# A change to a kernel

A Trainium2 kernel in Tile. Each change is traced through the code before it is run; then its result is given, and at the end why.

## The inputs

From the reference program:

~~~python
kernel_name = 'mk_recurrent_d1_jaxref_r4_5720d6'
~~~

The reference program's inputs, by name, type and shape:

~~~text
L0_attn_x: float32 [2, 2048, 256]
L0_attn_Ws: float32 [16, 256]
L0_attn_bs: float32 [16]
L0_attn_Wi: float32 [16, 256]
L0_attn_bi: float32 [16]
L0_attn_Wo: float32 [256, 16]
L0_attn_bo: float32 [256]
L0_attn_Wg: float32 [256, 256]
L0_attn_bg: float32 [256]
L0_attn_ln_w: float32 [256]
L0_attn_ln_b: float32 [256]
L0_attn_A: float32 [16, 16]
L0_ffn_input_ids: int32 [2, 128]
L0_ffn_gate_w: float32 [16, 256]
L0_ffn_gate_b: float32 [16]
L0_ffn_w13: float32 [16, 256, 256]
L0_ffn_w2: float32 [16, 256, 128]
L0_ffn_w13_s: float32 [256, 256]
L0_ffn_w2_s: float32 [256, 128]
~~~

## The kernel

This version passes the check below.

~~~python
from contextlib import ExitStack
import concourse.bass as bass
import concourse.tile as tile
from concourse import mybir
from concourse.masks import make_identity, make_upper_triangular
from concourse._compat import with_exitstack
F32 = mybir.dt.float32
F16 = mybir.dt.float16
I32 = mybir.dt.int32
U32 = mybir.dt.uint32
AF = mybir.ActivationFunctionType
ALU = mybir.AluOpType
AX = mybir.AxisListType
LN_EPS = 1e-5
TOPK = 4
ROUTE_SCALE = 2.5
WARM = (8, 1)
KEEP = 8
PACES = (0.5, 0.6, 0.55)
NPACE = (0.5, 0.9)
FPACE = (0.9, 0.8)
RPACE = (0.8, 0.4)
LATER = 2
SPACE = 0.5
RSQRT_GUESS = 1597463007.0
@with_exitstack
def kernel_body(
    ctx: ExitStack,
    tc: tile.TileContext,
    x: bass.AP,
    WsT: bass.AP,
    bs: bass.AP,
    WiT: bass.AP,
    bi: bass.AP,
    WoT: bass.AP,
    bo: bass.AP,
    WgT: bass.AP,
    bg: bass.AP,
    ln_w: bass.AP,
    ln_b: bass.AP,
    AT: bass.AP,
    gwT: bass.AP,
    gb: bass.AP,
    w13T: bass.AP,
    w2T: bass.AP,
    w13sT: bass.AP,
    w2sT: bass.AP,
    out: bass.AP,
):
    nc = tc.nc
    B, S, D = x.shape
    N = AT.shape[0]
    E = gwT.shape[1]
    I = w2T.shape[1]
    P = 128
    NC = D // P
    NG = 4
    J = B * S // (NG * P)
    L = 32
    LATE = 12
    CH = P * J // L
    T = 2 * P
    STARTS = (0, J, 20, 28)
    JT = [b - a for a, b in zip(STARTS, STARTS[1:] + (NG * J,))]
    RP = [jt * P for jt in JT]
    NT = [jt * TOPK + E for jt in JT]
    MT = [40, 56, 42, 24]
    PARTS = range(len(JT))
    JM, NM = max(JT), max(NT)
    FETCH = (7, 9, 0, 1)
    ONE = N
    assert B == 2 and NC == 2 and I == P and J == 8 and N == 16 and max(RP) <= 4096
    const = ctx.enter_context(tc.tile_pool(name="const", bufs=1))
    keep = ctx.enter_context(tc.tile_pool(name="keep", bufs=4))
    work = ctx.enter_context(tc.tile_pool(name="work", bufs=2))
    small = ctx.enter_context(tc.tile_pool(name="small", bufs=1))
    ps_gu = ctx.enter_context(tc.tile_pool(name="ps_gu", bufs=2, space=bass.MemoryType.PSUM))
    ps_y = ctx.enter_context(tc.tile_pool(name="ps_y", bufs=2, space=bass.MemoryType.PSUM))
    ps_t = ctx.enter_context(tc.tile_pool(name="ps_t", bufs=2, space=bass.MemoryType.PSUM))
    ps_r = ctx.enter_context(tc.tile_pool(name="ps_r", bufs=1, space=bass.MemoryType.PSUM))
    ps_b = ctx.enter_context(tc.tile_pool(name="ps_b", bufs=1, space=bass.MemoryType.PSUM))
    dram = ctx.enter_context(tc.tile_pool(name="dram", bufs=1, space=bass.MemoryType.DRAM))
    ctx.enter_context(tc.manual_schedule())
    def quarter(t, g):
        half = S // 2
        return t[g // 2, (g % 2) * half : (g % 2 + 1) * half, :].rearrange("(p j) d -> p j d", j=J)
    def place(g, j):
        i = g * J + j
        h = max(h for h in PARTS if STARTS[h] <= i)
        return h, i - STARTS[h]
    def within(g, j0, j1):
        while j0 < j1:
            h, at = place(g, j0)
            j2 = min(j1, j0 + JT[h] - at)
            yield h, at, j0, j2
            j0 = j2
    xs, ys, scattered = {}, {}, {}
    for h in PARTS:
        xs[h] = dram.tile([(NT[h] + E) * P, D], F32, tag=f"xs{h}", name=f"xs_{h}")
        ys[h] = dram.tile([NT[h] * P, D], F32, tag=f"ys{h}", name=f"ys_{h}")
        scattered[h] = []
    def pair_of(rows, t):
        return rows.rearrange("(t p) d -> p t d", p=P)[:, t : t + 2, :]
    def one_of(rows, t):
        return rows[t * P : (t + 1) * P, :]
    xn = {}
    def home(shape, name, *keys):
        at = PLACES[keys]
        return keep.tile(shape, F32, tag=f"big{at}", name=name, bufs=1)
    PLACES = {("xn", g): g for g in range(NG)}
    PLACES.update({("xnT", g): NG + g for g in range(NG)})
    PLACES.update({("gate", 0): 2 * NG, ("gate", 1): NG, ("gate", 2): NG + 1, ("gate", 3): NG + 2})
    PLACES.update({("oh", h): 2 * NG + 1 for h in PARTS})
    def load_x(g):
        xn[g] = home([P, J, D], f"xn_{g}", "xn", g)
        for j in range(0, J, 2):
            nc.sync.dma_start(out=xn[g][:, j : j + 2, :], in_=quarter(x, g)[:, j : j + 2, :])
    warm = const.tile([P, 1], F32, name="warm")
    nc.vector.memset(warm, 0.0)
    nc.scalar.activation(warm, warm, AF.Silu)
    load_x(0)
    gw = const.tile([P, NC, E], F32, name="gw")
    nc.scalar.dma_start(out=gw, in_=gwT.rearrange("(c p) e -> p c e", p=P))
    gbb = const.tile([P, E], F32, name="gbb")
    nc.scalar.dma_start(out=gbb, in_=gb.broadcast_to([P, E]))
    lnw = const.tile([P, NC, 1], F32, name="lnw")
    nc.scalar.dma_start(out=lnw, in_=ln_w.rearrange("(c p) o -> p c o", p=P))
    wsw = const.tile([P, NC, N], F32, name="wsw")
    nc.scalar.dma_start(out=wsw, in_=WsT.rearrange("(c p) n -> p c n", p=P))
    wiw = const.tile([P, NC, N], F32, name="wiw")
    nc.scalar.dma_start(out=wiw, in_=WiT.rearrange("(c p) n -> p c n", p=P))
    lnb = const.tile([P, NC, 1], F32, name="lnb")
    nc.scalar.dma_start(out=lnb, in_=ln_b.rearrange("(c p) o -> p c o", p=P))
    wg = const.tile([P, NC, D], F32, name="wg")
    nc.scalar.dma_start(out=wg, in_=WgT.rearrange("(c p) e -> p c e", p=P))
    brow = work.tile([1, D + 2 * N], F32, tag="yt", name="brow")
    nc.scalar.dma_start(out=brow[:, 0:D], in_=bg)
    nc.scalar.dma_start(out=brow[:, D : D + N], in_=bs)
    nc.scalar.dma_start(out=brow[:, D + N : D + 2 * N], in_=bi)
    gin = const.tile([P, NC, E + N], F32, name="gin")
    ident = const.tile([P, P], F32, name="ident")
    make_identity(nc, ident)
    ones = const.tile([P, P], F32, name="ones")
    nc.gpsimd.memset(ones, 1.0)
    iota_e = const.tile([P, E, JM], F16, name="iota_e")
    nc.gpsimd.iota(iota_e, pattern=[[1, E], [0, JM]], base=0, channel_multiplier=0,
                   allow_small_or_imprecise_dtypes=True)
    iota_p = const.tile([P, 1], F32, name="iota_p")
    nc.gpsimd.iota(iota_p, pattern=[[1, 1]], base=0, channel_multiplier=1,
                   allow_small_or_imprecise_dtypes=True)
    before = const.tile([P, P], F32, name="before")
    make_upper_triangular(nc, before, diag=False)
    going = {}
    for n in sorted(set(JT)):
        going[n] = const.tile([P, E, n], F16, name=f"going_{n}")
        nc.gpsimd.memset(going[n], 1.0)
        nc.gpsimd.memset(going[n][:, :, 0:1], 0.0)
    u_tok = const.tile([P, J, NG, 32], F32, name="u_tok")
    nc.gpsimd.memset(u_tok, 0.0)
    nc.gpsimd.memset(u_tok[:, :, :, ONE : ONE + 1], 40.0)
    a_bd = const.tile([P, P], F32, name="a_bd")
    nc.gpsimd.memset(a_bd, 0.0)
    h_in = const.tile([P, CH], F32, name="h_in")
    nc.gpsimd.memset(h_in, 0.0)
    tick = const.tile([1, 1], F32, name="tick")
    bcat = const.tile([P, D + N], F32, name="bcat")
    w13s = const.tile([P, NC, 2 * I], F32, name="w13s")
    w2s = const.tile([P, D], F32, name="w2s")
    w13 = const.tile([P, E, NC, 2 * I], F32, name="w13")
    w2 = const.tile([P, E, D], F32, name="w2")
    wob = const.tile([P, D], F32, name="wob")
    def load_shared():
        nc.sync.dma_start(out=w13s, in_=w13sT.rearrange("(c p) f -> p c f", p=P))
        nc.sync.dma_start(out=w2s, in_=w2sT)
    def load_experts():
        for e in range(0, E, 4):
            for c in range(NC):
                nc.sync.dma_start(
                    out=w13[:, e : e + 4, c, :],
                    in_=w13T[e : e + 4, c * P : (c + 1) * P, :].rearrange("e p f -> p e f"),
                )
            nc.sync.dma_start(
                out=w2[:, e : e + 4, :], in_=w2T[e : e + 4].rearrange("e p f -> p e f")
            )
    def load_others():
        for g in range(NG):
            nc.sync.dma_start(out=a_bd[32 * g : 32 * g + N, 32 * g : 32 * g + N], in_=AT)
            nc.sync.dma_start(out=wob[32 * g : 32 * g + N, :], in_=WoT)
            nc.sync.dma_start(out=wob[32 * g + ONE : 32 * g + ONE + 1, :], in_=bo)
    def input_weights():
        nc.vector.tensor_copy(gin[:, :, 0:E], gw)
        nc.vector.tensor_add(wsw, wsw, wiw)
        for c in range(NC):
            nc.vector.tensor_scalar_mul(gin[:, c, E : E + N], wsw[:, c, :], lnw[:, c, :])
    def weights():
        nc.vector.tensor_add(brow[:, D : D + N], brow[:, D : D + N], brow[:, D + N : D + 2 * N])
        lnb_r = work.tile([P, NC, P], F32, tag="yt", name="lnb_r")
        for c in range(NC):
            nc.scalar.activation(lnb_r[:, c, :], ones, AF.Copy, scale=lnb[:, c, :])
        yield 0.6
        pb = ps_t.tile([P, 512], F32, tag="xt", name="pb")
        for rhs, w, at in ((wg, D, 0), (wsw, N, D)):
            for c in range(NC):
                nc.tensor.matmul(
                    pb[:, at : at + w], lhsT=lnb_r[:, c, :], rhs=rhs[:, c, :],
                    start=(c == 0), stop=False,
                )
            nc.tensor.matmul(
                pb[:, at : at + w], lhsT=ones[0:1, :], rhs=brow[:, at : at + w],
                start=False, stop=True,
            )
        nc.scalar.copy(bcat, pb[:, 0 : D + N])
        for c in range(NC):
            nc.scalar.activation(wg[:, c, :], wg[:, c, :], AF.Copy, scale=lnw[:, c, :])
        yield 1.0
    gate, hhs, sc, rs2, xnT = {}, {}, {}, {}, {}
    def rsqrt(rs, v, h):
        bits = small.tile(list(v.shape), I32, tag="bits", name="bits")
        t = small.tile(list(v.shape), F32, tag="t", name="t")
        nc.vector.tensor_single_scalar(bits, v.bitcast(I32), 1, op=ALU.logical_shift_right)
        nc.vector.tensor_scalar_mul(h, v, -0.5)
        nc.vector.tensor_scalar(rs.bitcast(I32), bits, -1.0, RSQRT_GUESS, ALU.mult, ALU.add)
        for _ in range(3):
            yield 0.5
            nc.vector.tensor_mul(t, rs, rs)
            nc.vector.tensor_mul(t, t, h)
            nc.vector.scalar_tensor_tensor(rs, t, 1.5, rs, ALU.add, ALU.mult)
        yield 0.2
    def norms(segs, hurry=False):
        tiles = [(g, j) for g, j0, j1 in segs for j in range(j0, j1)]
        n, name = len(tiles), "_".join(f"{g}{j0}" for g, j0, _ in segs)
        st = small.tile([P, n, 6], F32, tag="st", name=f"st_{name}")
        mv = small.tile([P, n, 2], F32, tag="mv", name=f"mv_{name}")
        for i, (g, j) in enumerate(tiles):
            nc.vector.bn_stats(st[:, i, :], xn[g][:, j, :])
            nc.vector.bn_aggr(mv[:, i, :], st[:, i, :])
            if i % 2:
                yield 1.1
        v = small.tile([P, 2, n], F32, tag="v", name=f"v_{name}")
        h = small.tile([P, 2, n], F32, tag="h", name=f"h_{name}")
        rs = small.tile([P, 2, n], F32, tag="rs", name=f"rs_{name}", bufs=4)
        i = 0
        for g, j0, j1 in segs:
            rs2[g, j0, j1] = rs[:, 1, i : i + j1 - j0]
            for j in range(j0, j1):
                rs2[g, j] = rs[:, 1, i : i + 1]
                i += 1
        def second():
            nc.vector.reciprocal(v[:, 1, :], v[:, 0, :])
            nc.vector.tensor_mul(v[:, 1, :], v[:, 1, :], mv[:, :, 1])
            nc.vector.tensor_scalar_add(v[:, 1, :], v[:, 1, :], LN_EPS)
        nc.vector.tensor_scalar_add(v[:, 0, :], mv[:, :, 1], LN_EPS)
        if hurry:
            yield from rsqrt(rs[:, 0, :], v[:, 0, :], h[:, 0, :])
        else:
            second()
            yield from rsqrt(rs, v, h)
            shift = small.tile([P, n], F32, tag="shift", name=f"shift_{name}")
            nc.vector.scalar_tensor_tensor(
                shift, mv[:, :, 0], -1.0, rs[:, 0, :], ALU.mult, ALU.mult
            )
        for i, (g, j) in enumerate(tiles):
            if hurry or i % 2:
                nc.vector.tensor_scalar(
                    xn[g][:, j, :], xn[g][:, j, :], mv[:, i, 0:1], rs[:, 0, i : i + 1],
                    ALU.subtract, ALU.mult,
                )
            else:
                nc.scalar.activation(
                    xn[g][:, j, :], xn[g][:, j, :], AF.Identity,
                    bias=shift[:, i : i + 1], scale=rs[:, 0, i : i + 1],
                )
            if i % 2:
                yield 0.7
        if hurry:
            input_weights()
            second()
            yield from rsqrt(rs[:, 1, :], v[:, 1, :], h[:, 1, :])
    def turn_x(g, jj):
        pt = ps_t.tile([P, NC, T], F32, tag="xt", name=f"pt_{g}_{jj}")
        for c in range(NC):
            for b in range(2):
                nc.tensor.transpose(
                    pt[:, c, b * P : (b + 1) * P], xn[g][:, jj + b, c * P : (c + 1) * P], ident
                )
        nc.scalar.copy(xnT[g][:, jj // 2], pt)
    def scores_of(h, at, n):
        if h not in sc:
            sc[h] = small.tile([P, JT[h], E], F32, tag=f"sc{h}", name=f"sc_{h}")
        return sc[h][:, at : at + n, :]
    inputs_of = {}
    def front(g, j0=0, j1=J):
        pg = ps_b.tile([P, J, E + N], F32, tag="tab", name=f"pg_{g}_{j0}")
        if g not in xnT:
            xnT[g] = home([P, J // 2, NC, T], f"xnT_{g}", "xnT", g)
        turn_x(g, j0)
        yield 0.5
        if g == 0:
            for jj in range(j0, j1, 2):
                if jj + 2 < j1:
                    turn_x(g, jj + 2)
                    yield 0.5
                for b in range(2):
                    for c in range(NC):
                        nc.tensor.matmul(
                            pg[:, jj + b, :], lhsT=xnT[g][:, jj // 2, c, b * P : (b + 1) * P],
                            rhs=gin[:, c, :], start=(c == 0), stop=(c == NC - 1),
                        )
                yield 0.4
            got = pg.rearrange("p (q b) n -> p q b n", b=2)
        else:
            for jj in range(j0 + 2, j1, 2):
                turn_x(g, jj)
                yield 0.5
            W = E + N
            up = pg.rearrange("p j n -> p (j n)")
            for c in range(NC):
                for q in range(J // 2):
                    nc.tensor.matmul(
                        up[q * W : (q + 1) * W, :], lhsT=gin[:, c, :], rhs=xnT[g][:, q, c, :],
                        start=(c == 0), stop=(c == NC - 1),
                    )
            sT = work.tile([P, 2, P], F32, tag="hh", name=f"sT_{g}")
            nc.scalar.copy(sT, up.rearrange("p (b t) -> p b t", b=2))
            yield 1.0
            ps = ps_t.tile([P, 2, J // 2, W], F32, tag="xt", name=f"ps_{g}")
            for b in range(2):
                nc.tensor.transpose(ps[:, b].rearrange("p q n -> p (q n)"), sT[:, b, :], ident)
            got = ps.rearrange("p b q n -> p q b n")
        for h, at, a, b in within(g, j0, j1):
            nc.scalar.activation(
                scores_of(h, at, b - a).rearrange("p (q b) n -> p q b n", b=2),
                got[:, a // 2 : b // 2, :, 0:E], AF.Tanh, scale=0.5,
            )
        if g == 0:
            us = small.tile([P, J, N], F32, tag="us", name="us")
            nc.scalar.copy(us.rearrange("p (q b) n -> p q b n", b=2), got[:, :, :, E : E + N])
            inputs_of[0] = us.rearrange("p (q b) n -> p q b n", b=2)
        else:
            inputs_of[g] = got[:, :, :, E : E + N]
            inputs(g)
        yield 0.6
    def inputs(g):
        u = u_tok[:, :, g, 0:N]
        nc.vector.tensor_mul(
            u.rearrange("p (q b) n -> p q b n", b=2), inputs_of[g],
            rs2[g, 0, J].rearrange("p (q b) -> p q b", b=2).unsqueeze(3).broadcast_to([P, J // 2, 2, N]),
        )
        nc.vector.tensor_add(
            u, u, bcat[:, D : D + N].unsqueeze(1).broadcast_to([P, J, N])
        )
    def project(g, early=False, j0=0, j1=J):
        if g not in gate:
            gate[g] = home([P, J, D], f"gate_{g}", "gate", g)
            hhs[g] = keep.tile([P, J * P], F32, tag="hhs", name=f"hhs_{g}")
        xT = {j: xnT[g][:, j // 2] for j in range(j0, j1, 2)}
        for j in range(j0, j1, 2):
            for b in range(2):
                pc = ps_y.tile([P, 512], F32, tag="y", name=f"pc_{g}_{j}_{b}")
                for c in range(NC):
                    nc.tensor.matmul(
                        pc[:, 0:D], lhsT=xT[j][:, c, b * P : (b + 1) * P], rhs=wg[:, c, :],
                        start=(c == 0), stop=(c == NC - 1),
                    )
                if early:
                    nc.scalar.copy(gate[g][:, j + b, :], pc[:, 0:D])
                yield 0.9
                if not early:
                    biased(g, j + b, pc[:, 0:D])
            hh = hhs[g][:, j * P : (j + 2) * P]
            for i in range(2):
                gu = ps_gu.tile([P, 512], F32, tag="gu", name=f"gus_{g}_{j}_{i}")
                for c in range(NC):
                    nc.tensor.matmul(
                        gu[:, 0:T], lhsT=w13s[:, c, i * I : (i + 1) * I], rhs=xT[j][:, c, :],
                        start=(c == 0), stop=(c == NC - 1),
                    )
                if i == 0:
                    nc.scalar.activation(hh, gu[:, 0:T], AF.Silu)
                yield 0.9
            nc.vector.tensor_mul(hh, gu[:, 0:T], hh)
            if not early:
                opened(g, j)
            yield 0.8
    def biased(g, j, v):
        nc.vector.scalar_tensor_tensor(
            gate[g][:, j, :], v, rs2[g, j], bcat[:, 0:D], ALU.mult, ALU.add
        )
    def opened(g, j):
        nc.scalar.activation(
            gate[g][:, j : j + 2, :], gate[g][:, j : j + 2, :], AF.Tanh, scale=0.5
        )
    def late(g, j0, j1):
        for j in range(j0, j1, 2):
            for b in range(2):
                biased(g, j + b, gate[g][:, j + b, :])
            opened(g, j)
            yield 1.0
    wk, texp, rows_at, i8 = {}, {}, {}, {}
    odd = const.tile([1, len(JT) + 1], F32, name="odd")
    routed, placed = set(), set()
    iota_e1 = const.tile([P, E], F32, name="iota_e1")
    nc.gpsimd.iota(iota_e1, pattern=[[1, E]], base=0, channel_multiplier=0,
                   allow_small_or_imprecise_dtypes=True)
    own = const.tile([P, E], F32, name="own")
    nc.gpsimd.memset(own, 1.0)
    nc.gpsimd.affine_select(own, own, pattern=[[-P // E, E]], compare_op=ALU.is_ge, fill=0.0,
                            base=0, channel_multiplier=1)
    nc.gpsimd.affine_select(own, own, pattern=[[P // E, E]], compare_op=ALU.is_ge, fill=0.0,
                            base=P // E - 1, channel_multiplier=-1)
    eighth = {}
    for h in PARTS:
        eighth[h] = const.tile([P, 2], F32, name=f"eighth_{h}")
        nc.gpsimd.iota(eighth[h], pattern=[[1, 2]], base=NT[h] * P // 8, channel_multiplier=2,
                       allow_small_or_imprecise_dtypes=True)
    def apart(ins, group):
        tc.declare_no_dep(ins, group=group, reason="rows differ")
        tc.add_to_no_dep_group(group, ins)
        nc.gpsimd.memset(tick, 0.0)
    def fill_first():
        source = u_tok.rearrange("p j g n -> p (j g n)")
        n = source.shape[1] // D
        for rows, t0 in ((xs[0], 0), (ys[0], MT[0] // n * n)):
            for t in range(t0, NT[0], 2 * n):
                nc.sync.dma_start(
                    out=rows[t * P : (t + 2 * n) * P, :].rearrange(
                        "(q p t) d -> p q (t d)", p=P, t=n
                    ),
                    in_=source.unsqueeze(1).broadcast_to([P, 2, n * D]),
                )
    def fill_behind(h):
        for rows, t0 in ((xs[h], TOPK * JT[h]), (ys[h], MT[h])):
            for t in range(t0, NT[h], J):
                n = min(J, NT[h] - t)
                nc.sync.dma_start(
                    out=rows[t * P : (t + n) * P, :].rearrange("(t p) d -> p t d", p=P),
                    in_=xn[0][:, 0:n, :],
                )
    def fill(h, at8):
        for i in range(2):
            ins = nc.gpsimd.indirect_dma_start(
                out=xs[h].rearrange("(r e) d -> r (e d)", e=8), in_offset=None,
                out_offset=bass.IndirectOffsetOnAxis(ap=at8[:, i : i + 1], axis=0),
                in_=xn[0].rearrange("p j d -> p (j d)"),
            )
            apart(ins.ins, f"fill{h}")
    def best(g):
        for h, at, a, b in within(g, 0, J):
            n = b - a
            s = sc[h][:, at : at + n, :]
            if h not in i8:
                i8[h] = small.tile([P, JT[h], 8], U32, tag=f"i8{h}", name=f"i8_{h}")
            nc.vector.tensor_scalar(s, s, 0.5, 0.5, ALU.mult, ALU.add)
            bia = small.tile([P, J, E], F32, tag="bia", name=f"bia_{g}_{a}")
            m8 = small.tile([P, J, 8], F32, tag="m8", name=f"m8_{g}_{a}")
            nc.vector.tensor_add(bia[:, 0:n], s, gbb.unsqueeze(1).broadcast_to([P, n, E]))
            yield 0.4
            for j in range(0, n, 4):
                for jj in range(j, min(j + 4, n)):
                    nc.vector.max(m8[:, jj, :], bia[:, jj, :])
                for jj in range(j, min(j + 4, n)):
                    nc.vector.max_index(i8[h][:, at + jj, :], m8[:, jj, :], bia[:, jj, :])
                yield 1.0
    def route(h):
        s, jt, ntile = sc[h], JT[h], NT[h]
        f8 = small.tile([P, TOPK, jt], F16, tag="f8", name=f"f8_{h}")
        nc.vector.tensor_copy(f8, i8[h][:, :, 0:TOPK].rearrange("p j k -> p k j"))
        both = home([P, (TOPK * 3 + 3) * E * jt // 2], f"oh_{h}", "oh", h)
        tmp = both[:, 0 : TOPK * E * jt].rearrange("p (k e j) -> p k e j", k=TOPK, e=E)
        halves = both[:, TOPK * E * jt :].bitcast(F16).rearrange("p (k e j) -> p k e j", k=TOPK + 3, e=E)
        oh, half, mask = halves[:, 0:TOPK], halves[:, TOPK : TOPK + 2], halves[:, TOPK + 2]
        nc.vector.tensor_tensor(
            oh, f8.unsqueeze(2).broadcast_to([P, TOPK, E, jt]),
            iota_e[:, :, 0:jt].unsqueeze(1).broadcast_to([P, TOPK, E, jt]), ALU.is_equal,
        )
        yield 0.05 * jt
        nc.vector.tensor_add(half, oh[:, 0:2], oh[:, 2:4])
        nc.vector.tensor_add(mask, half[:, 0], half[:, 1])
        yield 0.05 * jt
        rows = small.tile([P, E], F32, tag="rows", name=f"rows_{h}")
        nc.vector.tensor_reduce(rows, mask, AX.X, ALU.add)
        pr = ps_t.tile([P, 512], F32, tag="xt", name=f"pr_{h}")
        nc.tensor.matmul(pr[:, 0:E], lhsT=before, rhs=rows, start=True, stop=True)
        nc.tensor.matmul(pr[:, E : 2 * E], lhsT=ones, rhs=rows, start=True, stop=True)
        pos = small.tile([P, E, jt], F32, tag="r1", name=f"pos_{h}")
        nc.vector.tensor_tensor_scan(
            pos.rearrange("p e j -> p (e j)"), going[jt].rearrange("p e j -> p (e j)"),
            mask.rearrange("p e j -> p (e j)"), 0.0, ALU.mult, ALU.add,
        )
        ci = small.tile([P, E], I32, tag="ci", name=f"ci_{h}")
        nc.vector.tensor_scalar_add(ci, pr[:, E : 2 * E], float(P - 1))
        nc.vector.tensor_single_scalar(ci, ci, P.bit_length() - 1, op=ALU.logical_shift_right)
        nt = small.tile([P, E], F32, tag="nt", name=f"nt_{h}")
        nc.vector.tensor_copy(nt, ci)
        end = small.tile([P, 1, E], F32, tag="end", name=f"end_{h}")
        nc.vector.tensor_tensor_scan(end[:, 0, :], ones[:, 0:E], nt, 0.0, ALU.mult, ALU.add)
        off = small.tile([P, E, 1], F32, tag="off", name=f"off_{h}")
        nc.vector.tensor_sub(off[:, :, 0], end[:, 0, :], nt)
        nc.vector.scalar_tensor_tensor(
            off[:, :, 0], off[:, :, 0], float(P), pr[:, 0:E], ALU.mult, ALU.add
        )
        nc.vector.scalar_tensor_tensor(
            pos, pos, -1.0, off.broadcast_to([P, E, jt]), ALU.add, ALU.add
        )
        yield 2.0
        tl = small.tile([P, E], F32, tag="tl", name=f"tl_{h}")
        nc.vector.scalar_tensor_tensor(
            tl, end[:, 0, :], -float(ntile + 1), iota_e1, ALU.add, ALU.subtract
        )
        nc.vector.scalar_tensor_tensor(tl, nt, 0.0, tl, ALU.is_gt, ALU.mult)
        nc.vector.tensor_mul(tl, tl, own)
        ll = small.tile([P, 1], F32, tag="ll", name=f"ll_{h}")
        nc.vector.tensor_reduce(ll, tl, AX.X, ALU.add)
        at8 = keep.tile([P, 2], I32, tag="at8", name=f"at8_{h}", bufs=3)
        nc.vector.scalar_tensor_tensor(
            at8, ll.broadcast_to([P, 2]), float(P // 8), eighth[h], ALU.mult, ALU.add
        )
        if h:
            fill(h, at8)
            send_rest(h - 1)
        nc.vector.tensor_mul(tmp, oh, pos.unsqueeze(1).broadcast_to([P, TOPK, E, jt]))
        yield 0.07 * jt
        sf = small.tile([P, jt * TOPK], F32, tag="sf", name=f"sf_{h}")
        nc.vector.tensor_reduce(
            sf.rearrange("p (j k) -> p j k", k=TOPK), tmp.rearrange("p k e j -> p j k e"),
            AX.X, ALU.add,
        )
        rows_at[h] = keep.tile([P, jt * TOPK], I32, tag="rows_at", name=f"rows_at_{h}", bufs=4)
        nc.vector.tensor_copy(rows_at[h], sf)
        placed.add(h)
        yield 0.1 * jt
        te = small.tile([P, E], F32, tag="te", name=f"te_{h}")
        nc.vector.tensor_tensor(te, iota_p.broadcast_to([P, E]), end[:, 0, :], ALU.is_ge)
        tf = small.tile([P, 1], F32, tag="tf", name=f"tf_{h}")
        nc.vector.tensor_reduce(tf, te, AX.X, ALU.add)
        pe = ps_t.tile([P, 512], F32, tag="xt", name=f"pe_{h}")
        nc.tensor.matmul(pe[0:1, 0:ntile], lhsT=tf, rhs=ident[:, 0:ntile], start=True, stop=True)
        texp[h] = keep.tile([1, ntile], I32, tag="texp", name=f"texp_{h}", bufs=4)
        nc.vector.tensor_scalar_min(texp[h], pe[0:1, 0:ntile], float(E - 1))
        nc.vector.tensor_scalar(
            odd[:, h : h + 1], end[0:1, 0, E - 1 : E], -float(MT[h]), 0.0, ALU.add, ALU.max
        )
        yield 1.0
        routed.add(h)
        wk[h] = keep.tile([P, jt, TOPK], F32, tag=f"wk{h}", name=f"wk_{h}", bufs=1)
        turned = small.tile([P, E, jt], F32, tag="r1", name=f"turned_{h}")
        nc.scalar.copy(turned, s.rearrange("p j e -> p e j"))
        nc.vector.tensor_mul(tmp, oh, turned.unsqueeze(1).broadcast_to([P, TOPK, E, jt]))
        yield 0.07 * jt
        nc.vector.tensor_reduce(wk[h], tmp.rearrange("p k e j -> p j k e"), AX.X, ALU.add)
        den = small.tile([P, jt], F32, tag="den", name=f"den_{h}")
        nc.vector.tensor_reduce(den, wk[h], AX.X, ALU.add)
        nc.vector.reciprocal(den, den)
        nc.vector.tensor_scalar_mul(den, den, ROUTE_SCALE)
        nc.vector.tensor_mul(wk[h], wk[h], den.unsqueeze(2).broadcast_to([P, jt, TOPK]))
        yield 0.07 * jt + 0.4
    U = u_tok.rearrange("p j g n -> p j (g n)")
    H = const.tile([P, J, P], F32, name="H")
    end1 = const.tile([P, CH], F32, name="end1")
    miss = const.tile([P, 1], F32, name="miss")
    odd_sum = const.tile([1, 1], F32, name="odd_sum")
    n_odd = const.tile([1, 1], I32, name="n_odd")
    per = P // CH
    def at(t, s):
        return t[:, s % J, s // J :: per]
    def run(first):
        for s in range(LATE if first else 0, L):
            if first and s == LATE:
                nc.scalar.activation(at(H, s), at(U, s), AF.Tanh)
                yield 1.0
                continue
            pr = ps_r.tile([P, CH], F32, tag="rec", name="pr")
            nc.tensor.matmul(
                pr, lhsT=a_bd, rhs=(h_in if s == 0 else at(H, s - 1)), start=True, stop=True
            )
            hs = small.tile([P, CH], F32, tag="hs", name="hs", bufs=2)
            nc.vector.tensor_add(hs, pr, at(U, s))
            nc.scalar.activation(at(H, s), hs, AF.Tanh)
            yield 1.0
    def hand_on():
        end = at(H, L - 1)
        nc.vector.tensor_copy(h_in[:, 1:CH], end[:, 0 : CH - 1])
        for g in (1, 3):
            nc.vector.tensor_copy(
                h_in[32 * g : 32 * (g + 1), 0:1], end[32 * (g - 1) : 32 * g, CH - 1 : CH]
            )
    def recurrence():
        for jj in range(0, J, 4):
            pu = ps_t.tile([P, 512], F32, tag="xt", name=f"pu_{jj}")
            for j in range(jj, jj + 4):
                nc.tensor.transpose(pu[:, (j - jj) * P : (j - jj + 1) * P], U[:, j, :], ident)
            nc.vector.tensor_copy(U[:, jj : jj + 4, :], pu.rearrange("p (j t) -> p j t", j=4))
            yield 1.0
        yield from run(True)
        hand_on()
        nc.vector.tensor_copy(end1, at(H, L - 1))
        yield 1.0
        yield from run(False)
        ne = small.tile([P, CH], F32, tag="ne", name="ne")
        nc.vector.tensor_tensor(ne, end1, at(H, L - 1), ALU.not_equal)
        nc.vector.tensor_reduce(miss, ne, AX.X, ALU.add)
        pn = ps_r.tile([P, CH], F32, tag="rec", name="pn")
        nc.tensor.matmul(pn[0:1, 0:1], lhsT=miss, rhs=ones[:, 0:1], start=True, stop=True)
        nc.vector.tensor_copy(odd[:, len(JT) :], pn[0:1, 0:1])
        yield 1.0
    PE = [mybir.EngineType.PE]
    AHEAD = 8
    pairs = [(h, t) for h in PARTS for t in range(0, MT[h], 2)]
    eid, xrow, xT, gus, hid, yrow = {}, {}, {}, {}, {}, {}
    ACT, DVE = [mybir.EngineType.Activation], [mybir.EngineType.DVE]
    def experts_of(numbers, engines=PE):
        _, got = nc.values_load_multi_w_load_instructions(
            numbers, engines=engines, min_val=0, max_val=E - 1,
            skip_runtime_bounds_check_because="a sum of comparisons, at most E - 1",
        )
        return got if isinstance(got, (list, tuple)) else [got]
    left = {}
    def send(h):
        left[h] = [(i, k) for i in range(JT[h]) for k in range(TOPK)]
        send_rest(h, 0 if h == len(JT) - 1 else KEEP)
    def send_rest(h, n=0):
        while len(left[h]) > n:
            i, k = left[h].pop(0)
            g, j = divmod(STARTS[h] + i, J)
            ins = nc.gpsimd.indirect_dma_start(
                out=xs[h], in_=xn[g][:, j, :], in_offset=None,
                out_offset=bass.IndirectOffsetOnAxis(
                    ap=rows_at[h][:, TOPK * i + k : TOPK * i + k + 1], axis=0
                ),
            )
            scattered[h].append(ins.ins)
            apart(ins.ins, f"scatter{h}")
    def fetch(h, i, k, rows):
        nc.gpsimd.indirect_dma_start(
            out=rows, out_offset=None, in_=ys[h],
            in_offset=bass.IndirectOffsetOnAxis(
                ap=rows_at[h][:, TOPK * i + k : TOPK * i + k + 1], axis=0
            ),
        )
    def after_all_sent(ins, h):
        for sins in scattered[h]:
            tc.add_manual_dep(
                ins.ins, sins.name,
                mybir.DependencyInfo(mybir.DependencyClass.Sync, mybir.DependencyReason.DATA),
                reason="all rows of the part are in their slots",
            )
    def load_pair(n):
        h, t = pairs[n]
        xrow[n] = work.tile([P, 2, D], F32, tag="xrow", name=f"xrow_{n}", bufs=3)
        ins = nc.sync.dma_start(
            out=xrow[n].rearrange("p i d -> p (i d)"), in_=pair_of(xs[h], t)
        )
        after_all_sent(ins, h)
    def store_pair(n):
        h, t = pairs[n]
        nc.sync.dma_start(
            out=pair_of(ys[h], t), in_=yrow[n].rearrange("p i d -> p (i d)")
        )
    def turn_in(n):
        pt = ps_t.tile([P, NC, 2, P], F32, tag="xt", name=f"xt_{n}")
        for c in range(NC):
            for i in range(2):
                nc.tensor.transpose(pt[:, c, i, :], xrow[n][:, i, c * P : (c + 1) * P], ident)
        xT[n] = work.tile([P, NC, 2, P], F32, tag="xT", name=f"xT_{n}")
        nc.scalar.copy(xT[n], pt)
    w1, of_copy = {}, {}
    def weights_a(n):
        weights_of(n, 0)
    def weights_b(n):
        weights_of(n, 1)
    def weights_of(n, i):
        h, t = pairs[n]
        if t % AHEAD == 0:
            m = min(AHEAD, MT[h] - t)
            got = experts_of(texp[h][0:1, t + i : t + m : 2], DVE if i and h < LATER else ACT)
            for j, e in enumerate(got):
                of_copy[h, t + 2 * j + i] = e
        w1[n, i] = work.tile([P, NC, 2 * I], F32, tag="w1", name=f"w1_{n}_{i}", bufs=3)
        own = w13[:, bass.ds(of_copy[h, t + i], 1), :, :].rearrange("p e c f -> p (e c f)")
        to = w1[n, i].rearrange("p c f -> p (c f)")
        if i and h < LATER:
            nc.vector.tensor_copy(to, own)
        else:
            nc.scalar.copy(to, own)
    def first(n):
        gus[n] = ps_gu.tile([P, 2, 2, P], F32, tag="gu", name=f"gu_{n}")
        first_of(n, 0)
    def first_of(n, i):
        for f in range(2):
            for c in range(NC):
                nc.tensor.matmul(
                    gus[n][:, f, i, :], lhsT=w1[n, i][:, c, f * I : (f + 1) * I],
                    rhs=xT[n][:, c, i, :], start=(c == 0), stop=(c == NC - 1),
                )
    def first_too(n):
        first_of(n, 1)
        hid[n] = work.tile([P, 2, P], F32, tag="hh", name=f"hh_{n}")
        nc.scalar.activation(hid[n], gus[n][:, 0], AF.Silu)
    def times(n):
        nc.vector.tensor_mul(hid[n], gus[n][:, 1], hid[n])
    def second(n):
        h, t = pairs[n]
        if t % AHEAD == 0:
            m = min(AHEAD, MT[h] - t)
            for i, e in enumerate(experts_of(texp[h][0:1, t : t + m])):
                eid[h, t + i] = e
        y = ps_y.tile([P, 2, D], F32, tag="y", name=f"y_{n}")
        for i in range(2):
            nc.tensor.matmul(
                y[:, i, :], lhsT=hid[n][:, i, :], rhs=w2[:, bass.ds(eid[h, t + i], 1), :],
                start=True, stop=True,
            )
        yrow[n] = work.tile([P, 2, D], F32, tag="yrow", name=f"yrow_{n}")
        nc.scalar.copy(yrow[n], y)
    def rest(h):
        for t in range(MT[h], NT[h]):
            e = experts_of(texp[h][0:1, t : t + 1])[0]
            xr = small.tile([P, D], F32, tag="r1", name=f"r_row_{h}_{t}")
            after_all_sent(nc.sync.dma_start(out=xr, in_=one_of(xs[h], t)), h)
            pt = ps_r.tile([P, NC, P], F32, tag="rec", name=f"r_xt_{h}_{t}")
            for c in range(NC):
                nc.tensor.transpose(pt[:, c, :], xr[:, c * P : (c + 1) * P], ident)
            xt = small.tile([P, NC, P], F32, tag="r2", name=f"r_t_{h}_{t}")
            nc.scalar.copy(xt, pt)
            gu = ps_r.tile([P, 2 * I], F32, tag="rec", name=f"r_gu_{h}_{t}")
            for c in range(NC):
                nc.tensor.matmul(
                    gu, lhsT=xt[:, c, :], rhs=w13[:, bass.ds(e, 1), c, :],
                    start=(c == 0), stop=(c == NC - 1),
                )
            hh = small.tile([P, D], F32, tag="r1", name=f"r_hh_{h}_{t}")
            nc.scalar.activation(hh[:, 0:I], gu[:, 0:I], AF.Silu)
            nc.vector.tensor_mul(hh[:, 0:I], gu[:, I : 2 * I], hh[:, 0:I])
            ph = ps_r.tile([P, P], F32, tag="rec", name=f"r_ph_{h}_{t}")
            nc.tensor.transpose(ph, hh[:, 0:I], ident)
            hT = small.tile([P, NC, P], F32, tag="r2", name=f"r_hT_{h}_{t}")
            nc.vector.tensor_copy(hT[:, 0, :], ph)
            y = ps_r.tile([P, D], F32, tag="rec", name=f"r_y_{h}_{t}")
            nc.tensor.matmul(
                y, lhsT=hT[:, 0, :], rhs=w2[:, bass.ds(e, 1), :], start=True, stop=True
            )
            yr = small.tile([P, D], F32, tag="r1", name=f"r_yr_{h}_{t}")
            nc.vector.tensor_copy(yr, y)
            nc.sync.dma_start(out=one_of(ys[h], t), in_=yr)
    def exceptions():
        nc.vector.tensor_reduce(odd_sum, odd, AX.X, ALU.add)
        nc.vector.tensor_copy(n_odd, odd_sum)
        yield 0.5
        r = nc.values_load(
            n_odd[0:1, 0:1], min_val=0, max_val=P * CH + sum(NT),
            skip_runtime_bounds_check_because="comparisons and tiles beyond the usual number",
        )
        with tc.If(r > 0):
            with tc.For_i(0, 2 * CH, 1):
                hand_on()
                all_of(run(False))
            for h in PARTS:
                rest(h)
        yield 1.0
    def gated(*gs):
        for j in range(0, J, 2):
            po = {
                g: (ps_b if g == gs[0] else ps_r).tile(
                    [P, 2, D], F32, tag="tab" if g == gs[0] else "rec", name=f"po_{g}_{j}"
                ) for g in gs
            }
            for b in range(2):
                for g in gs:
                    nc.tensor.matmul(
                        po[g][:, b, :], lhsT=H[32 * g : 32 * g + ONE + 1, j + b, :],
                        rhs=wob[32 * g : 32 * g + ONE + 1, :], start=True, stop=True,
                    )
            yield 0.9
            for g in gs:
                o = gate[g][:, j : j + 2, :]
                nc.vector.scalar_tensor_tensor(o, o, 1.0, po[g], ALU.add, ALU.mult)
                yield 0.6
                nc.vector.scalar_tensor_tensor(o, o, 0.5, xn[g][:, j : j + 2, :], ALU.mult, ALU.add)
                yield 0.6
    def tiles_of(h):
        return [divmod(i, J) for i in range(STARTS[h], STARTS[h] + JT[h], 2)]
    fetched = {}
    n_fetched = [0]
    def fetch_rows(h, n):
        at = FETCH[n_fetched[0] % len(FETCH)]
        n_fetched[0] += 1
        fetched[h, n] = keep.tile([P, 2, TOPK, D], F32, tag=f"big{at}", name=f"y4_{h}_{n}", bufs=1)
        for b in range(2):
            for k in range(TOPK):
                fetch(h, 2 * n + b, k, fetched[h, n][:, b, k, :])
    def finish(h):
        tiles = tiles_of(h)
        xr, yt = {}, {}
        DEPTH = len(FETCH)
        def load(n):
            if n < len(tiles):
                fetch_rows(h, n)
        def load_x2(n):
            g, j = tiles[n]
            xr[n] = work.tile([P, 2, D], F32, tag="xr", name=f"xr_{g}_{j}", bufs=3)
            nc.sync.dma_start(out=xr[n], in_=quarter(x, g)[:, j : j + 2, :])
        def last(n):
            g, j = tiles[n]
            nc.vector.tensor_mul(yt[n], gate[g][:, j : j + 2, :], yt[n])
            nc.vector.tensor_add(xr[n], yt[n], xr[n])
            nc.sync.dma_start(out=quarter(out, g)[:, j : j + 2, :], in_=xr[n])
        for n in range(2):
            load_x2(n)
        for n in range(DEPTH):
            load(n)
        yield 0.1
        for n, (g, j) in enumerate(tiles):
            yt[n] = work.tile([P, 2, D], F32, tag="yt", name=f"yt_{g}_{j}")
            py = ps_y.tile([P, 2, D], F32, tag="y", name=f"ysh_{g}_{j}")
            for b in range(2):
                nc.tensor.matmul(
                    py[:, b, :], lhsT=hhs[g][:, (j + b) * P : (j + b + 1) * P], rhs=w2s,
                    start=True, stop=True,
                )
            yield 0.9
            for b in range(2):
                for k in range(TOPK):
                    nc.vector.scalar_tensor_tensor(
                        yt[n][:, b, :], fetched[h, n][:, b, k, :], wk[h][:, 2 * n + b, k : k + 1],
                        py[:, b, :] if k == 0 else yt[n][:, b, :], ALU.mult, ALU.add,
                    )
                    if k % 2:
                        yield 1.0
            nc.scalar.activation(yt[n], yt[n], AF.Silu)
            yield 0.4
            load(n + DEPTH)
            if n > 0:
                last(n - 1)
                if n + 1 < len(tiles):
                    load_x2(n + 1)
            yield 1.2
        last(len(tiles) - 1)
        yield 1.2
    def chain(*parts):
        for part in parts:
            yield from part
    def in_turn(*parts):
        parts = list(parts)
        while parts:
            for part in list(parts):
                got = next(part, None)
                if got is None:
                    parts.remove(part)
                else:
                    yield got
    def all_of(part):
        for _ in part:
            pass
    LEAD = 2
    LAG = 3
    load_x(1)
    fill_first()
    load_x(2)
    load_x(3)
    load_shared()
    load_others()
    all_of(norms([(0, 0, J)], True))
    load_experts()
    for h in PARTS[1:]:
        fill_behind(h)
    def busy(n):
        pw = ps_gu.tile([P, 512], F32, tag="gu", name="pw")
        for _ in range(n):
            nc.tensor.matmul(
                pw, lhsT=ident, rhs=u_tok[:, 0:4, :, :].rearrange("p j g n -> p (j g n)"),
                start=True, stop=True,
            )
    busy(WARM[0])
    all_of(front(0))
    begin = weights()
    next(begin)
    early = project(0, True)
    sent = set()
    for n, _ in enumerate(chain(best(0), route(0))):
        if n == 0:
            all_of(begin)
            busy(WARM[1])
        if n > 5:
            next(early, None)
        if 0 in placed and 0 not in sent:
            sent.add(0)
            send(0)
    starts = [sum(MT[:h]) // 2 for h in PARTS]
    now = [0]
    done = {""}
    def mark(name):
        done.add(name)
        return
        yield
    def after(name, slot=0):
        while name not in done or now[0] < slot:
            yield None
    class Lane:
        def __init__(self, *parts):
            self.part, self.pace, self.credit, self.over = chain(*parts), 1.0, 0.0, False
        def gap(self):
            self.credit = min(self.credit + self.pace, 2.5)
            while self.credit > 0 and not self.over:
                got = next(self.part, "over")
                if got == "over":
                    self.over = True
                elif got is None:
                    break
                elif isinstance(got, tuple):
                    self.pace = got[0]
                else:
                    self.credit -= got
    def pace(v):
        yield (v,)
    def inputs_0():
        inputs(0)
        yield 0.5
    def rest_of(part):
        for _ in part:
            yield 0.9
    def sending(h):
        send(h)
        return
        yield
    norming = Lane(
        pace(NPACE[0]), norms([(1, 0, J)]), mark("n1"), norms([(2, 0, J)]), mark("n2"),
        after("1"), pace(NPACE[1]), norms([(3, 0, J)]), mark("n3"),
    )
    fronting = Lane(
        pace(FPACE[0]), after("n1"), front(1), mark("f1"), after("n2"), front(2), mark("f2"),
        after("n3"), front(3), mark("f3"),
    )
    routing = Lane(
        pace(RPACE[0]), after("f1"), best(1), after("f2"), best(2), route(1), sending(1), mark("1"),
        pace(RPACE[1]), after("f3"), best(3), inputs_0(), mark("u"), route(2), sending(2),
        route(3), sending(3), mark("2"), late(0, 0, J), mark("l0"),
    )
    filling = Lane(
        pace(PACES[0]), rest_of(early), after("f1"), project(1), mark("p1"), after("f2"), project(2),
        after("f3"), project(3), mark("p3"),
    )
    closing = Lane(
        pace(PACES[1]), after("p1"), after("rec"), after("l0"),
        exceptions(), gated(0, 1), pace(PACES[2]), finish(0), after("p3"), pace(PACES[1]), gated(2, 3), mark("gated"), pace(PACES[2]),
        after("", starts[2] + LAG + 1), finish(1), after("", starts[3] + LAG + 1), finish(2), mark("end"),
    )
    stepping = Lane(pace(SPACE), after("u"), recurrence(), mark("rec"))
    lanes = [norming, fronting, routing, filling, closing, stepping]
    def gaps(n):
        for _ in range(n):
            for lane in lanes:
                lane.gap()
    while 1 not in placed:
        gaps(1)
    for n in range(len(pairs) + LAG):
        now[0] = n
        while n + LEAD < len(pairs) and not scattered[pairs[n + LEAD][0]]:
            routing.gap()
        if 0 <= n - LAG:
            store_pair(n - LAG)
        for m in range(0 if n == 0 else n + LEAD, min(n + LEAD + 1, len(pairs))):
            load_pair(m)
        for stages in (
            ((turn_in, 0), (times, 2), (weights_a, 0)), ((first, 1),), ((weights_b, 0), (first_too, 1)), ((second, 2),)
        ):
            for stage, lag in stages:
                if 0 <= n - lag < len(pairs):
                    stage(n - lag)
            gaps(1)
    while not closing.over:
        now[0] += 1
        gaps(1)
    all_of(finish(len(JT) - 1))
_OUTS = [((2, 2048, 256), "float32")]
def kernel(**inputs):
    import numpy as _np
    import concourse.bacc as _bacc
    import concourse.tile as _tile
    from concourse import mybir as _mybir
    from concourse.bass_utils import run_bass_kernel_spmd as _run
    def arr(name):
        return _np.asarray(inputs[name])
    laid = {
        "x": arr("L0_attn_x"),
        "WsT": arr("L0_attn_Ws").T,
        "bs": arr("L0_attn_bs")[None, :],
        "WiT": arr("L0_attn_Wi").T,
        "bi": arr("L0_attn_bi")[None, :],
        "WoT": arr("L0_attn_Wo").T,
        "bo": arr("L0_attn_bo")[None, :],
        "WgT": arr("L0_attn_Wg").T,
        "bg": arr("L0_attn_bg")[None, :],
        "ln_w": arr("L0_attn_ln_w")[:, None],
        "ln_b": arr("L0_attn_ln_b")[:, None],
        "AT": arr("L0_attn_A").T,
        "gwT": arr("L0_ffn_gate_w").T,
        "gb": arr("L0_ffn_gate_b")[None, :],
        "w13T": arr("L0_ffn_w13").transpose(0, 2, 1),
        "w2T": arr("L0_ffn_w2").transpose(0, 2, 1),
        "w13sT": arr("L0_ffn_w13_s").T,
        "w2sT": arr("L0_ffn_w2_s").T,
    }
    nc = _bacc.Bacc("TRN2", target_bir_lowering=False, num_devices=1)
    arrays, args = {}, []
    for name, v in laid.items():
        a = _np.ascontiguousarray(v)
        arrays[f"in_{name}_dram"] = a
        args.append(nc.dram_tensor(f"in_{name}_dram", a.shape, _mybir.dt.from_np(a.dtype), kind="ExternalInput").ap())
    for i, (shape, dtype) in enumerate(_OUTS):
        dt = _mybir.dt.from_np(_np.dtype(dtype))
        args.append(nc.dram_tensor(f"out_{i}_dram", shape, dt, kind="ExternalOutput").ap())
    with _tile.TileContext(nc) as tc:
        kernel_body(tc, *args)
    r = _run(nc, [arrays], core_ids=[0])
    got = tuple(r.results[0][f"out_{i}_dram"] for i in range(len(_OUTS)))
    return got[0]
~~~

## The check

Each version is built for the chip and then run in the instruction-level simulator with its race detector on. The run must end, and the outputs must be finite and agree with the reference within bounds. A version can fail by a data race, a semaphore race, a deadlock, NaN or inf, wrong values, a read of memory that it has not written, or a refusal by the build. The simulator fills memory that was never written with NaN and refuses most reads of bytes that still belong to an earlier tile. Tile gives a tile its slot at its first write; tiles of one tag take their slots in the order in which the code first writes them, while other ready work may be reordered; a deadlock over slots is found when the kernel is built.

## Change 1, to the kernel above

~~~diff
--- before.py
+++ after.py
@@ -15,6 +15,7 @@
 TOPK = 4
 ROUTE_SCALE = 2.5
 WARM = (8, 1)
+OTHERS = (1, 1)
 KEEP = 8
 PACES = (0.5, 0.6, 0.55)
 NPACE = (0.5, 0.9)
@@ -288,7 +289,7 @@
         if h not in sc:
             sc[h] = small.tile([P, JT[h], E], F32, tag=f"sc{h}", name=f"sc_{h}")
         return sc[h][:, at : at + n, :]
-    inputs_of = {}
+    inputs_of, fronted = {}, set()
     def front(g, j0=0, j1=J):
         pg = ps_b.tile([P, J, E + N], F32, tag="tab", name=f"pg_{g}_{j0}")
         if g not in xnT:
@@ -339,6 +340,7 @@
         else:
             inputs_of[g] = got[:, :, :, E : E + N]
             inputs(g)
+        fronted.add(g)
         yield 0.6
     def inputs(g):
         u = u_tok[:, :, g, 0:N]
@@ -461,7 +463,8 @@
                 for jj in range(j, min(j + 4, n)):
                     nc.vector.max_index(i8[h][:, at + jj, :], m8[:, jj, :], bia[:, jj, :])
                 yield 1.0
-    def route(h):
+    sums_of = {}
+    def route(h, whole=True):
         s, jt, ntile = sc[h], JT[h], NT[h]
         f8 = small.tile([P, TOPK, jt], F16, tag="f8", name=f"f8_{h}")
         nc.vector.tensor_copy(f8, i8[h][:, :, 0:TOPK].rearrange("p j k -> p k j"))
@@ -542,6 +545,11 @@
         )
         yield 1.0
         routed.add(h)
+        sums_of[h] = tmp, oh
+        if whole:
+            yield from shares(h)
+    def shares(h):
+        s, jt, (tmp, oh) = sc[h], JT[h], sums_of[h]
         wk[h] = keep.tile([P, jt, TOPK], F32, tag=f"wk{h}", name=f"wk_{h}", bufs=1)
         turned = small.tile([P, E, jt], F32, tag="r1", name=f"turned_{h}")
         nc.scalar.copy(turned, s.rearrange("p j e -> p e j"))
@@ -853,11 +861,11 @@
             pass
     LEAD = 2
     LAG = 3
+    load_shared()
     load_x(1)
     fill_first()
     load_x(2)
     load_x(3)
-    load_shared()
     load_others()
     all_of(norms([(0, 0, J)], True))
     load_experts()
@@ -875,16 +883,23 @@
     begin = weights()
     next(begin)
     early = project(0, True)
-    sent = set()
-    for n, _ in enumerate(chain(best(0), route(0))):
+    for n, _ in enumerate(chain(best(0), route(0, False))):
         if n == 0:
             all_of(begin)
             busy(WARM[1])
         if n > 5:
             next(early, None)
-        if 0 in placed and 0 not in sent:
-            sent.add(0)
-            send(0)
+    send(0)
+    def when_fronted(g):
+        while g not in fronted:
+            yield None
+    others = chain(early, when_fronted(1), project(1, True))
+    for n, _ in enumerate(chain(
+        norms([(1, 0, J), (2, 0, J)]), shares(0), front(1), front(2), best(1), best(2), route(1, False),
+    )):
+        for _ in range(OTHERS[n > 20]):
+            next(others, None)
+    send(1)
     starts = [sum(MT[:h]) // 2 for h in PARTS]
     now = [0]
     done = {""}
@@ -916,28 +931,20 @@
         inputs(0)
         yield 0.5
     def rest_of(part):
-        for _ in part:
-            yield 0.9
+        for got in part:
+            yield got and 0.9
     def sending(h):
         send(h)
         return
         yield
-    norming = Lane(
-        pace(NPACE[0]), norms([(1, 0, J)]), mark("n1"), norms([(2, 0, J)]), mark("n2"),
-        after("1"), pace(NPACE[1]), norms([(3, 0, J)]), mark("n3"),
-    )
-    fronting = Lane(
-        pace(FPACE[0]), after("n1"), front(1), mark("f1"), after("n2"), front(2), mark("f2"),
-        after("n3"), front(3), mark("f3"),
-    )
+    norming = Lane(pace(NPACE[0]), norms([(3, 0, J)]), mark("n3"))
+    fronting = Lane(pace(FPACE[0]), after("n3"), front(3), mark("f3"))
     routing = Lane(
-        pace(RPACE[0]), after("f1"), best(1), after("f2"), best(2), route(1), sending(1), mark("1"),
-        pace(RPACE[1]), after("f3"), best(3), inputs_0(), mark("u"), route(2), sending(2),
-        route(3), sending(3), mark("2"), late(0, 0, J), mark("l0"),
+        pace(RPACE[0]), shares(1), inputs_0(), after("f3"), best(3), mark("u"), route(2), sending(2),
+        route(3), sending(3), mark("2"), late(0, 0, J), late(1, 0, J), mark("l0"),
     )
     filling = Lane(
-        pace(PACES[0]), rest_of(early), after("f1"), project(1), mark("p1"), after("f2"), project(2),
-        after("f3"), project(3), mark("p3"),
+        pace(PACES[0]), rest_of(others), mark("p1"), project(2), after("f3"), project(3), mark("p3"),
     )
     closing = Lane(
         pace(PACES[1]), after("p1"), after("rec"), after("l0"),
@@ -950,8 +957,6 @@
         for _ in range(n):
             for lane in lanes:
                 lane.gap()
-    while 1 not in placed:
-        gaps(1)
     for n in range(len(pairs) + LAG):
         now[0] = n
         while n + LEAD < len(pairs) and not scattered[pairs[n + LEAD][0]]:
~~~

### Trace

1. The hunks, in order.
- `OTHERS = (1, 1)`: one step of `others` per yield.
- `fronted`: a Python set, filled at the end of `front(g)`.
- `route(h, whole)` is split. `shares(h)` reads `tmp, oh` (tag `big9`) and `sc[h]`, and writes `wk[h]` and `turned` (tag `r1`).
- `load_shared()` moves ahead of `load_x(1)`.
- `send(0)` follows `route(0, False)`.
- New prologue: `norms` over groups 1 and 2 together, `shares(0)`, `front(1)`, `front(2)`, `best(1)`, `best(2)`, `route(1, False)`. It is interleaved with `others`, which is the rest of `project(0, True)` and then `project(1, True)`. `send(1)` follows.
- `rest_of` passes `None` on.
- Lanes are shortened. `shares(1)` and `late(1, 0, J)` go into `routing`, where `inputs_0()` moves ahead of `after("f3")`.
- `while 1 not in placed` is removed; it held no device wait.

2. One-slot tags. `home` gives `bufs=1`.
- big0-3: `xn[0..3]`, then fetched rows on big0 and big1.
- big4: `xnT[0]`, then `gate[1]`.
- big5: `xnT[1]`, then `gate[2]`.
- big6: `xnT[2]`, then `gate[3]`.
- big7: `xnT[3]`, then fetched rows.
- big8: `gate[0]`.
- big9: every `oh_h`, then fetched rows.
- `FETCH = (7, 9, 0, 1)`.

The schedule is `tc.manual_schedule()`, so the traced order matters. The test for each slot is that all readers of the old tile are traced before the first write of the new one.

3. Joint `norms`. `n = 16`: `st` is [P,16,6], and `v`, `h`, `rs`, `bits`, `t` are [P,2,16]. The growth is a few hundred bytes per partition. `rs2[1,0,8] = rs[:,1,0:8]` and `rs2[2,0,8] = rs[:,1,8:16]`. After the first segment `i` is 8, so the slice is taken at the right offset. `rs2[2,j]` is column 8+j. `inputs(2)` rearranges an 8-wide contiguous slice, which has the shape it expects. Tag `rs` has 4 slots and now 3 tiles. With `hurry` false, `second()` and `rsqrt` write `rs[:,1]` before any use.

4. big9 and `r1` around `shares(0)`. `oh_0` is written in `route(0, False)` and last read in `shares(0)`. That is traced before `route(1, False)` writes `oh_1`. Between them only `xnT` and `gate` use `home`, on other tags. The order on `r1` is `pos_0`, `turned_0`, `pos_1`, `turned_1`, `pos_2`. Each `pos` is last read by `tensor_mul(tmp, oh, pos...)` inside its own `route`. `shares(1)` is first in `routing`, ahead of `route(2)` in the same lane. `tmp` is overwritten in `shares` after `sf` has read it, and that is a tracked dependency on one tile. `sc[h]` keeps its own tag. `sc[1]` covers tiles 8..19: `front(1)` writes 0:8, `front(2)` writes 8:12, and `best(1)` and `best(2)` scale each range once, before `route(1)`.

5. How far `early` gets. `best(0)` yields 3 times and `route(0, False)` yields 6 times, so n runs 0..8. `n > 5` gives 3 steps of the 20 in `project(0, True)` (4 pairs × 5 yields). The joint `norms` yields 8 + 4 + 8 = 20 times (n = 0..19). The remaining 17 yields of `early` are taken at n = 0..16. At n = 17 `early` ends and `when_fronted(1)` yields `None`. So every read of `xnT[0]` is traced well before `gate[1]` first writes big4. `w13s` is loaded earlier than before, and its load precedes these matmuls.

6. When `project(1, True)` starts. `shares(0)` takes n = 20, 21. `front(1)` yields at 22 (first `turn_x`), 23-25, 26 (`yield 1.0`) and 27. `fronted.add(1)` runs before the yield at 27, so step 1 of the project comes at n = 27, with `xnT[1]` complete.
- `front(2)`: 28-33.
- `best(1)`: one segment of 8, 3 yields, 34-36.
- `best(2)`: `within(2,0,8)` gives two segments of 4 with 2 yields each, 37-40.
- `route(1, False)`: 41-46.

That is 20 steps, n = 27..46, so all yields of `project(1, True)` are consumed. The last `tensor_mul(hh, gu, hh)` precedes the 20th yield. `rest_of(others)` then ends at once, and `p1` is marked.

7. PSUM tags under this interleave. `project` uses `y` and `gu`, 2 slots each. In early mode `pc` is read by `scalar.copy` before its yield. The second `gu` is read one step later, and `front`, `best` and `route` use neither tag. `front(2)` uses `tab` and `xt`. `pg_2` is first written after `pg_1` was copied to `sT`. `ps_g` is read by the Tanh and `inputs(g)` with no yield in between. On `xt`, `pr_1` is read up to the `off` lines before `pe_1`. `sT` (tag `hh`) is read directly by two transposes. None of these can hold a slot for a reader that is traced later on a blocked queue.

8. `send` and `fill`. `send(0)` leaves `KEEP = 8` of 32 scatters. `route(1)` calls `fill(1, at8)` and then `send_rest(0)`, so `scattered[0]` is complete before `load_pair(0)` adds `after_all_sent`. `rows_at[0]` is written before `send(0)`. The source `xn[0]` is overwritten by nothing except the in-place norm.

Is part 1 complete before its first load? `send(1)` leaves 8 scatters, which go out in `route(2)`. The first part-1 pair is index 20, loaded at n = 18, after 72 gaps.
- `norming`, pace 0.5: cost 4×1.1 + 1.7 + 4×0.7 = 8.9, about 18 gaps.
- `front(3)`: cost 3.6 at 0.9, with banked credit, about 3 gaps.
- `routing`, pace 0.8: `best(3)` costs 2.4. `route(2)` costs 0.4 + 0.4 + 2.0 before `send_rest(1)`. That is about 5 more gaps.

The scatters are traced near gap 27, ahead of 72. `route(2)` and `route(3)` cost about 6.3 and 4.3, so `send_rest(2)` falls near gap 37 and `sending(3)` near gap 40. Pair 48 loads at n = 46.

9. `project(2)` at gap 1. It writes big5; the last readers of `xnT[1]` are in `project(1)`, which is finished. `rs2[2,j]` and `bcat` are written. In the lanes it shares `y` and `gu` with the pair stages. `pc` is held for one lane step, about 2 gaps at pace 0.5, while `second` makes one `y` tile per 4 gaps and reads it at once. `gus[n]` is first written in group 2 and read by `times` in group 1 of the next trip. A project `gu` tile may need the slot in between: the order on the tag can be `gus[n]`, project `gu` i=0, project `gu` i=1. The third write on PE waits for the first of the two slots to come free: that of project `gu` i=0 after its Silu, or that of `gus[n]` after `times(n)` on DVE. `times(n)` needs only `first_too(n)`. Steps cost 0.9 at pace 0.5, so i=0 comes no earlier than gap 2 and i=1 two gaps later, or one gap later when 0.1 credit is left over. In the one-gap case `first_too` is traced at the start of group 3, before that group's gap. The matmul that waits is therefore behind `first_too` on PE. With banked credit, as for `project(3)` after `f3`, the burst covers the two `pc` steps and at most one `gu`. `project(2)` lasts about 36 gaps, so `f3` is already set and no credit is banked. The remaining question is DVE order: `times(n)` against the project's `tensor_mul`, which comes a step later still, about gap 5 or after.

10. `late(1)`. `gate[1]` holds raw copies until `late(1, 0, J)` applies `biased` and `opened` once each. `mark("l0")` follows it, and `closing` waits `after("l0")` before `gated(0, 1)`. `inputs_0()` precedes `mark("u")`, and `inputs(1..3)` precede `f3`. `recurrence` therefore transposes a full `U`. `us` has its own tag.

11. Fetch slots. `finish(0)` first writes big7 and big9. `shares(3)` ends before `l0`. `project(3)` ends near gap 72. `rec` comes at about 27 + 110 gaps (cost 55 at pace 0.5), so it is later. `rest(h)` reuses `r1` after `turned_3`.

12. Weighing. No fault was found on any slot, scatter list or value path. The riskiest new access is the first write of `gate[1]` into big4, closed by `chain(early, when_fronted(1), ...)`. Next is the deferred read of `oh`, closed by `shares(1)` leading `routing`. The residual risk is a slot deadlock on `gu` or `y` from the shifted interleave in step 9, where the margins are about a gap. The forecast is a pass.

Verdict before the run: it passes the check (chance of passing: 77 in 100).

### Result

The version passed the check.

## Why change 1 passed

A near version deadlocked:

~~~text
DeadlockException: Deadlock detected!
Tile oh_1_859 (needed by I-860, InstTensorTensor from kernel.py::475) is waiting for a slot of tag 'big9' of pool 'keep' (bufs=1); all of that tag's slots are held by oh_0_396.
If the tiles on a line above must be live at the same time, raise bufs= for their tag or give some of them another tag.
  line 1017, in kernel: with _tile.TileContext(nc) as tc:
~~~

From that version to this one:

~~~diff
--- before.py
+++ after.py
@@ -896,5 +896,5 @@
     others = chain(early, when_fronted(1), project(1, True))
     for n, _ in enumerate(chain(
-        norms([(1, 0, J), (2, 0, J)]), front(1), front(2), best(1), best(2), route(1, False),
+        norms([(1, 0, J), (2, 0, J)]), shares(0), front(1), front(2), best(1), best(2), route(1, False),
     )):
         for _ in range(OTHERS[n > 20]):
@@ -941,5 +941,5 @@
     fronting = Lane(pace(FPACE[0]), after("n3"), front(3), mark("f3"))
     routing = Lane(
-        pace(RPACE[0]), shares(0), shares(1), inputs_0(), after("f3"), best(3), mark("u"), route(2), sending(2),
+        pace(RPACE[0]), shares(1), inputs_0(), after("f3"), best(3), mark("u"), route(2), sending(2),
         route(3), sending(3), mark("2"), late(0, 0, J), late(1, 0, J), mark("l0"),
     )
~~~

The weakest point is tag `big9`. `PLACES` maps every `("oh", h)` to `2 * NG + 1` = 9, and `home` passes `bufs=1`, so all `oh_h` tiles share one slot. The change defers the last use of `oh_0` into `shares(0)`: `nc.vector.tensor_mul(tmp, oh, turned...)` and the `tensor_reduce` over `tmp`. Under `tc.manual_schedule()` the deciding rule comes from the code and the message: a tag with one slot can go to the next tile only after the current tile's last access, so where that access and the next tile's first write are on the same engine, the access must be traced before that write.

The line that keeps this right is `norms([(1, 0, J), (2, 0, J)]), shares(0), front(1), ..., route(1, False)`. It puts `shares(0)` ahead of the `is_equal` `tensor_tensor` that first writes `oh_1`. `shares(1)` leading `routing`, ahead of `route(2)`, does the same for `oh_1`. The kernel before the change was protected because these lines ran inside `route(h)` itself.

The near version moved `shares(0)` into `routing`, after `route(1, False)`. Its message names the pair: `oh_1_859`, needed by `I-860` (InstTensorTensor), waits for `big9`, held by `oh_0_396`. Both are VectorE work, so the blocked write sits ahead of the reads that would free the slot. Tile found this while building, so no program reached a chip.

The trace in hindsight. Step 4 decided it: `shares(0)` before `route(1, False)` on `big9`. Step 12 ranked this risk second and cited `shares(1)`; the near run broke at `shares(0)`.

Step 5: "`route(0, False)` yields 6 times, so n runs 0..8" and "3 steps" hold. It yields 0.05jt twice, 2.0, 0.07jt, 0.1jt and 1.0, which is 6. The step stands. Step 8: "4×1.1 + 1.7 + 4×0.7 = 8.9" holds, but "`best(3)` costs 2.4" is false: `within(3, 0, J)` gives two segments of 4 at 0.4 + 1.0 each, which is 2.8. The costs "about 6.3 and 4.3" are also false: with `shares` included, `route(2)` costs 6.68 and `route(3)` costs 5.04. These errors move the estimates by a few gaps, and the margins to the loads remain. Step 11: "cost 55" is false by one (2 + 20 + 1 + 32 + 1 = 56).

Step 9 and the gap counts in steps 8 and 11 were estimates. The pass settles the `gu`/`y` deadlock doubt for this build only.

To carry over. When part of a generator is split off and deferred under `tc.manual_schedule()`, list the `bufs=1` tiles it still touches. Check that it is traced before the first write of the next tile of the same tag.
